# A change to a kernel

A Trainium2 kernel in raw Bass. Each change is traced through the code before it is run; then its result is given, and at the end why.

## The inputs

From the reference program:

~~~python
kernel_name = 'mk_lm_tower_d1_tok_ids4096_r4_e9ab71'
~~~

The reference program's inputs, by name, type and shape:

~~~text
x: int32 [16, 1024]
L0_tok_wte: float32 [1025, 64]
L0_tok_w1: float32 [1024, 64]
L0_tok_b1: float32 [64]
L0_tok_w2: float32 [64, 1024]
L0_tok_b2: float32 [1024]
L0_ffn_W: float32 [1024, 1024]
L0_ffn_bias: float32 [1024]
L0_ffn_A: float32 [16, 16, 1024]
L0_ffn_Bf: float32 [16, 1024, 16]
L0_ffn_coeffs: float32 [16]
L0_ffn_scales: float32 [16]
~~~

## The kernel

This version passes the check below. Parts that the changes do not touch are left out, as marked.

~~~python
import numpy as np
import concourse.bass as bass
from concourse import mybir
from concourse.alu_op_type import AluOpType as ALU
from contextlib import ExitStack
F32 = mybir.dt.float32
F32R = mybir.dt.float32r
I32 = mybir.dt.int32
U32 = mybir.dt.uint32
ACT = mybir.ActivationFunctionType
AX = mybir.AxisListType
P = 128
NSEQ, T, L = 16, 1024, 1024
E = 64
J = 16
VOCAB = 1024
NT = T // P
NE, R = 16, 16
ER = NE * R
KC = L // P
HALF = T // 2
EPS = 1e-5
GAP = 112.0
TOPK = 6
PAD = J
SPAN = PAD + T
XW = 32
NX = 8
def ge(eng, sem, count):
    if not isinstance(count, int) or count > 0:
        eng.wait_ge(sem, count)
def wait_alone(eng, sem, count, passed):
    eng.wait_ge(sem, count)
    if not isinstance(count, int):
        eng.sem_inc(passed, 1)
def tower_kernel(nc, ids, wte, w1, b1, w2, b2, wT, bias, aT, bfT, coeffs, scales,
                 ident, dft, idft, acf, lags, out, force_general=False):
    ctx = ExitStack()
    with ctx:
        def sb(name, shape, dt=F32):
            return ctx.enter_context(nc.sbuf_tensor(name, shape, dt))
        def ps(name, shape):
            return ctx.enter_context(nc.psum_tensor(name, shape, F32))
        def sem(name):
            return ctx.enter_context(nc.semaphore(name))
        xbar_twice = nc.dram_tensor("xbar_twice", (2 * L,), F32, kind="Internal").ap()
# ... lines 47 to 57 left out
        w_hi = sb("w_hi", [P, L], F32R)
        w_lo = sb("w_lo", [P, L], F32R)
# ... lines 60 to 72 left out
        u_hi = [sb(f"u_hi{p}", [P, T], F32R) for p in range(2)]
        u_lo = [sb(f"u_lo{p}", [P, T], F32R) for p in range(2)]
        xT = [sb(f"xT{p}", [P, NT // 2 * P], F32R) for p in range(2)]
        a_sb = [sb(f"a_sb{p}", [P, NT]) for p in range(2)]
        mean_sb = [sb(f"mean_sb{p}", [P, NT]) for p in range(2)]
# ... lines 78 to 96 left out
        obuf = sb("obuf", [P, 4, 2, L])
# ... lines 98 to 117 left out
        def hankel(c):
            tile = (P * c + 512) > L
            return lagged[tile][:, P * c - 512 * tile:P * c - 512 * tile + 512]
        g_hT = odd[:, 0:T]
        o_ps = ps("o_ps", [P, 4, 512])
# ... lines 123 to 126 left out
        def tiles_of(seq, odd_tiles):
            return seq.rearrange("p (j two n) -> p j two n", two=2, n=P)[:, :, odd_tiles, :]
        def pair_bank(bank, odd_tiles):
            return bank[E * odd_tiles:E * odd_tiles + E, :].rearrange("p (j n) -> p j n", n=P)
        def y_view(hh):
            return (mix_ps, sum_ps)[hh][:, 0:4 * (E + 3)].rearrange("p (j two n) -> p j two n", j=2, two=2)
        def in_pairs(rows):
            if len(rows.shape) == 2:
                return rows.rearrange("p (two j) -> p j two", two=2)
            return rows.rearrange("p (two j) n -> p j two n", two=2)
# ... lines 137 to 176 left out
        et_lo_kept = sem("et_lo_kept")
        et_top_kept = sem("et_top_kept")
        et_back_kept = sem("et_back_kept")
        conv_done = sem("conv_done")
        odd_kept = sem("odd_kept")
        shifts_added = sem("shifts_added")
        tanh_done = sem("tanh_done")
        h_done = sem("h_done")
        h_ready = sem("h_ready")
        h_saved = sem("h_saved")
        y_done = sem("y_done")
        prod_ready = sem("prod_ready")
        quad_ready = sem("quad_ready")
        var_ready = sem("var_ready")
        cert_step = sem("cert_step")
        scal_step = sem("scal_step")
        u_ready = sem("u_ready")
        x_step = sem("x_step")
        x_ready = sem("x_ready")
        h_hi_kept = sem("h_hi_kept")
        h_lo_kept = sem("h_lo_kept")
        ut_done = sem("ut_done")
        hi_kept = sem("hi_kept")
        lo_kept = sem("lo_kept")
        xt_done = sem("xt_done")
        xt_kept = sem("xt_kept")
        o_done = sem("o_done")
        oa_kept = sem("oa_kept")
        ov_kept = sem("ov_kept")
        stored = [sem(f"stored{q}") for q in range(4)]
        v_dve = sem("v_dve")
        v_pool = sem("v_pool")
        flag_set = sem("flag_set")
        g_pe, g_dve, g_act, g_pool = sem("g_pe"), sem("g_dve"), sem("g_act"), sem("g_pool")
        g_link = sem("g_link")
        pool_passed, sp_passed, dve_passed = (
            sem(f"{eng}_passed") for eng in ("pool", "sp", "dve"))
        g_table_in, g_stored = sem("g_table_in"), sem("g_stored")
        out_pairs = out.rearrange("s (q i p) o -> (s q) p i o", i=2, p=P)
        out_tiles = out.rearrange("s (i p) o -> (s i) p o", p=P)
        FIRST = 4
        def in_step(k, g, u):
            return isinstance(g, int) and 2 * g + u == k
        def steps(eng, step, after_step0, after_step1):
            for k in range(FIRST):
                step(k // 2, k % 2, True, k >= 1, k >= 2)
                if k == 0:
                    after_step0()
                if k == 1:
                    after_step1()
            with eng.Fori(FIRST // 2, NSEQ // 2) as g:
                step(g, 0, True, True, True)
                step(g, 1, True, True, True)
            for k in range(NSEQ, NSEQ + 2):
                step(k // 2, k % 2, False, k <= NSEQ, True)
        block = ctx.enter_context(nc.Block())
        @block.sync
        def _(sp):
            def load_wT(c):
                sp.dma_start(wT_sb[:, c:c + 2, :], wT[P * c:P * (c + 2), :].rearrange("(c p) n -> p c n", p=P)).then_inc(wT_in[c // 2], 16)
            def row_in(n, row):
                sp.dma_start(extra[n:n + 1, :].bitcast(F32), row.bitcast(F32)).then_inc(row0_in, 16)
# ... lines 239 to 253 left out
                width = L - P * n
                sp.dma_start(lagged[n][:, 0:width].bitcast(F32), bass.AP(xbar_twice.tensor, 512 * n + 1, [[1, P], [1, width]])).then_inc(hankel_in, 16)
            sp.wait_ge(base_hi_set, 2)
            sp.wait_ge(base_lo_set, 2)
            for n, row in ((0, b_hi), (1, b_lo), (5, bias_hi), (6, bias_lo), (7, bias_hi)):
                row_in(n, row)
            sp.wait_ge(g_hi_set, 2)
            for n in (2, 4):
                row_in(n, g_hi)
            sp.wait_ge(g_lo_set, 2)
            row_in(3, g_lo)
            sp.wait_ge(row0_in, 16 * NX)
            for i in range(1, 4):
                sp.dma_start(extra[XW * i:XW * i + NX, :].bitcast(F32), extra[0:NX, :].bitcast(F32)).then_inc(rows_in, 16)
            def step(g, u, front, mid, back):
                if back:
                    c = 2 * (g - 1) + u
                    last = not front and not mid
                    for q in range(3 if last else 4):
                        sp.wait_ge(oa_kept, NT * c + 2 * q + 2)
                        sp.wait_ge(ov_kept, NT * c + 2 * q + 2)
                        sp.dma_start(out_pairs[bass.ds(4 * c + q, 1)].rearrange("a p i o -> (a p) i o"),
                                     obuf[:, q, :, :]).then_inc(stored[q], 16)
                    if last:
                        sp.wait_ge(oa_kept, NT * c + 7)
                        sp.wait_ge(ov_kept, NT * c + 7)
                        sp.dma_start(out_tiles[NT * c + 6], obuf[:, 3, 0, :]).then_inc(stored[3], 16)
                        sp.wait_ge(oa_kept, NT * c + 8)
                        sp.dma_start(out_tiles[NT * c + 7][:, 0:512], obuf[:, 3, 1, 0:512]).then_inc(stored[3], 16)
                        sp.wait_ge(ov_kept, NT * c + 8)
                        sp.dma_start(out_tiles[NT * c + 7][:, 512:L], obuf[:, 3, 1, 512:L]).then_inc(stored[3], 16)
            steps(sp, step, lambda: None, lambda: None)
            for q in range(4):
                sp.wait_ge(stored[q], 16 * (NSEQ + 2 * (q == 3)))
            sp.wait_ge(flag_set, 1)
            need = sp.value_load(flag[0:1, 0:1], min_val=0, max_val=1)
            table = obuf[:, :, :, :].rearrange("p a b n -> p (a b) n")
            with sp.If(need != 0):
                with sp.Fori(0, NSEQ * NT) as t:
                    for n, (src, used, count) in enumerate((
                            (dft, g_dve, 10 * t + 1), (acf, g_pe, 11 * t + 4), (lags, g_pe, 11 * t + 5),
                            (dft, g_dve, 10 * t + 5), (idft, g_pe, 11 * t + 7), (wT, g_pe, 11 * t + 8))):
                        sp.wait_ge(used, count)
                        dst, rows = (table[:, 0, :], src) if n == 2 else (table, src.rearrange("(c p) n -> p c n", p=P))
                        sp.dma_start(dst, rows).then_inc(g_table_in, 16)
                        wait_alone(sp, g_table_in, 96 * t + 16 * n + 16, sp_passed)
                    sp.wait_ge(g_dve, 10 * t + 10)
                    sp.dma_start(out_tiles[bass.ds(t, 1)].rearrange("a p o -> (a p) o"), g_hT[:, :]).then_inc(g_stored, 16)
                    wait_alone(sp, g_stored, 16 * t + 16, sp_passed)
        @block.gpsimd
        def _(pool):
            def gather(s, p, uses):
                ge(pool, et_done, uses)
                pool.tensor_copy(idx_now[p][:, :], ids_sb[:, bass.ds(NT * s, NT)]).then_inc(idx_ready, 1)
                wait_alone(pool, idx_ready, s + 1, pool_passed)
            def gather_rows(p, i):
                pool.indirect_dma_start(
                    gathered[p][:, i, :], None, wte,
                    bass.IndirectOffsetOnAxis(ap=idx_now[p][:, i:i + 1].bitcast(U32), axis=0),
                ).then_inc(rows_gathered[p], 16)
            pool.memset(x_row[:, :, :, :].bitcast(F32), 0.0)
# ... lines 315 to 322 left out
            for i in range(NT):
                gather_rows(0, i)
            def step(g, u, front, mid, back, last=False):
                a, b = 2 * g + u, 2 * g + u - 1
                more = front and not last
                if in_step(1, g, u):
                    pool.wait_ge(half_set, 1)
                    pool.tensor_scalar(minus_half[:, :], minus_half[:, :], 1.0, -0.5, ALU.mult, ALU.add).then_inc(half_set, 1)
                if more:
                    gather(a + 1, 1 - u, a)
                    for i in range(3):
                        gather_rows(1 - u, i)
                if mid:
                    pb = 1 - u
                    wait_alone(pool, var_ready, b + 1, pool_passed)
                    pool.tensor_scalar(var_eps[:, :], var[:, :], 1.0, EPS, ALU.mult, ALU.add).then_inc(scal_step, 1)
                    wait_alone(pool, scal_step, 7 * b + 1, pool_passed)
                    if in_step(1, g, u):
                        pool.wait_ge(half_set, 2)
                    pool.tensor_tensor(inv_std[:, :], var_eps[:, :], minus_half[:, :], ALU.pow).then_inc(scal_step, 1)
                    wait_alone(pool, scal_step, 7 * b + 2, pool_passed)
                    pool.tensor_scalar(a_sb[pb][:, :], inv_std[:, :], 1.0, None, ALU.add).then_inc(scal_step, 1)
                    wait_alone(pool, scal_step, 7 * b + 3, pool_passed)
                    pool.tensor_tensor(a_sq[:, :], a_sb[pb][:, :], a_sb[pb][:, :], ALU.mult).then_inc(scal_step, 1)
                    wait_alone(pool, scal_step, 7 * b + 4, pool_passed)
                    pool.tensor_tensor(var2[:, :], a_sq[:, :], var[:, :], ALU.mult).then_inc(scal_step, 1)
                    wait_alone(pool, scal_step, 7 * b + 5, pool_passed)
                    pool.tensor_scalar(var2_eps[:, :], var2[:, :], 1.0, EPS, ALU.mult, ALU.add).then_inc(scal_step, 1)
                    wait_alone(pool, scal_step, 7 * b + 6, pool_passed)
                    pool.tensor_tensor(beta[:, :], var2_eps[:, :], minus_half[:, :], ALU.pow).then_inc(scal_step, 1)
# ... lines 353 to 378 left out
        def _(act):
# ... lines 380 to 383 left out
            act.dma_start(pad_col[:, :], wte[VOCAB:VOCAB + 1, :].rearrange("a e -> e a")).then_inc(pad_in, 16)
            act.dma_start(bias_row[:, :], bias).then_inc(bias_in, 16)
            act.dma_start(er_ld[:, 0:2], coeffs).then_inc(small_in, 16)
            act.dma_start(er_ld[:, 2:4], scales).then_inc(small_in, 16)
# ... lines 388 to 394 left out
            nc.scalar.copy(shift_hi[:, :, :], w1_ld).then_inc(shift_hi_set, 1)
            nc.scalar.copy(w_hi[0:E + 1, :], w2c[:, :]).then_inc(base_hi_set, 1)
            act.wait_ge(bias_in, 16)
            nc.scalar.copy(bias_hi, bias_row[:, :]).then_inc(base_hi_set, 1)
            act.wait_ge(pad_conv_done, 1)
            nc.scalar.copy(odd[0:E, 0:1], conv_ps[0:E, 0:1]).then_inc(pad_conv_kept, 1)
            def tile_out(c, pc, i):
                q = i // 2
                if i % 2 == 0:
                    ge(act, stored[q], 16 * c)
                act.wait_ge(o_done, NT * c + i + 1)
                nc.scalar.activation(obuf[:, q, i % 2, 0:512], o_ps[:, 2 * (i % 2), :], ACT.Identity,
                                     bias=mean_sb[pc][:, i:i + 1], scale=a_sb[pc][:, i:i + 1]).then_inc(oa_kept, 1)
            def step(g, u, front, mid, back):
                a, b, c = 2 * g + u, 2 * g + u - 1, 2 * (g - 1) + u
                pb = 1 - u
                def keep_et_hi():
                    act.wait_ge(et_done, a + 1)
                    for odd_tiles in range(2):
                        nc.scalar.copy(tiles_of(et_hl[u][0:E, PAD:SPAN], odd_tiles),
                                       pair_bank(et_ps, odd_tiles)).then_inc(et_hi_kept, 1)
                def keep_et_back():
                    act.wait_ge(et_hi_kept, 2 * a + 2)
                    nc.scalar.copy(et_hh[u][E:P, PAD + 8:PAD + 8 + T], et_hl[u][0:E, PAD:SPAN].bitcast(F32)).then_inc(et_back_kept, 1)
                def keep_odd(hh):
                    act.wait_ge(conv_done, 2 * a + hh + 1)
                    ge(act, shifts_added, 2 * a + hh)
                    n = HALF - hh
                    nc.scalar.copy(odd[0:E, HALF * hh + 1:HALF * hh + 1 + n], conv_ps[E:P, 0:n]).then_inc(odd_kept, 1)
                def take_tanh(hh):
                    act.wait_ge(shifts_added, 2 * a + hh + 1)
                    rows = slice(E * hh, E * (hh + 1))
                    nc.scalar.activation(hT[u][rows, 0:HALF], hT[u][rows, 0:HALF], ACT.Tanh,
                                         bias=b1_col[rows, 0:1]).then_inc(tanh_done, 1)
                def keep_h_hi(n):
                    act.wait_ge(tanh_done, 2 * b + 2)
                    dst, src = ((u_hi[pb][0:E, 0:HALF], hT[pb][0:E, 0:HALF]), (hT[pb][E:P, HALF:T].bitcast(F32R), hT[pb][E:P, 0:HALF]),
                                (u_hi[pb][0:E, HALF:T], hT[pb][E:P, 0:HALF]))[n]
                    nc.scalar.copy(dst, src).then_inc(h_hi_kept, 1)
                def keep_h_rows():
                    act.wait_ge(h_done, b + 1)
                    ge(act, h_saved, b)
                    nc.scalar.copy(in_pairs(h_row[:, :, 0:E]),
                                   sum_ps[:, :].rearrange("p (j two e) -> p j two e", two=2, e=E)).then_inc(h_ready, 1)
                if mid and not front:
                    keep_h_rows()
                if back:
                    tile_out(c, u, 0)
                if mid and front and not in_step(1, g, u):
                    keep_h_rows()
                if front:
# ... lines 446 to 459 left out
                if in_step(1, g, u):
                    act.wait_ge(row0_in, 16 * 5)
                    act.wait_ge(g_done, 1)
                    nc.scalar.copy(w_hi[E:P, :], o_ps[0:E, 0:2, :].rearrange("p a n -> p (a n)")).then_inc(g_hi_set, 1)
                    nc.scalar.copy(g_hi, o_ps[E:E + 1, 0:2, :].rearrange("p a n -> p (a n)")).then_inc(g_hi_set, 1)
                if front:
                    keep_odd(0)
                if mid and not front:
                    keep_h_hi(0)
                if back:
                    tile_out(c, u, 4)
                if front:
                    take_tanh(0)
                if mid and not front:
                    keep_h_hi(1)
                if back:
                    tile_out(c, u, 5)
                if mid and not front:
                    keep_h_hi(2)
                if back and not front and not mid:
                    tile_out(c, u, 6)
                if front and not in_step(1, g, u):
                    keep_odd(1)
                if mid:
                    act.wait_ge(ut_done, b + 1)
                    for odd_tiles in range(2):
                        nc.scalar.copy(tiles_of(u_hi[pb][E:P, :], odd_tiles), pair_bank(sum_ps, odd_tiles)).then_inc(hi_kept, 1)
                    act.wait_ge(xt_done, b + 1)
                    nc.scalar.copy(xT[pb][:, :], et_ps[:, :]).then_inc(xt_kept, 1)
                if in_step(1, g, u):
                    keep_odd(1)
                if front:
                    take_tanh(1)
                if back and (front or mid):
                    tile_out(c, u, 6)
                if back:
                    tile_out(c, u, 7)
            steps(act, step, lambda: None, lambda: None)
            act.wait_ge(flag_set, 1)
            need = act.value_load(flag[0:1, 0:1], min_val=0, max_val=1)
            with act.If(need != 0):
                with act.Fori(0, NSEQ * NT) as t:
                    act.wait_ge(g_pe, 11 * t + 1)
                    nc.scalar.copy(g_hT[0:E + 1, 0:P], mix_ps[0:E + 1, 0:P]).then_inc(g_act, 1)
                    act.wait_ge(g_pe, 11 * t + 3)
                    nc.scalar.copy(hT[1][:, :], o_ps[:, 2:4, :].rearrange("p a n -> p (a n)")).then_inc(g_act, 1)
                    act.wait_ge(g_pe, 11 * t + 4)
                    spec = gathered[0][:, :, :].rearrange("p i n -> p (i n)")
                    nc.scalar.copy(spec, o_ps[:, 0:2, :].rearrange("p a n -> p (a n)"))
                    nc.scalar.activation(gathered[1][:, :, :].rearrange("p i n -> p (i n)"),
                                         o_ps[:, 0:2, :].rearrange("p a n -> p (a n)"), ACT.Square).then_inc(g_act, 1)
                    act.wait_ge(g_dve, 10 * t + 4)
                    nc.scalar.activation(g_row[:, 16:16 + TOPK], g_row[:, 8:8 + TOPK], ACT.Exp, bias=g_row[:, 3:4],
                                         accum_out=g_row[:, 2:3]).then_inc(g_act, 1)
                    act.wait_ge(g_pe, 11 * t + 6)
                    nc.scalar.copy(hT[1][:, :], o_ps[:, 2:4, :].rearrange("p a n -> p (a n)")).then_inc(g_act, 1)
                    act.wait_ge(g_pe, 11 * t + 7)
                    nc.scalar.copy(gathered[1][:, :, :].rearrange("p i n -> p (i n)"),
                                   o_ps[:, 0:2, :].rearrange("p a n -> p (a n)")).then_inc(g_act, 1)
                    act.wait_ge(g_pe, 11 * t + 9)
                    nc.scalar.copy(hT[1][:, :], o_ps[:, 2:4, :].rearrange("p a n -> p (a n)")).then_inc(g_act, 1)
        @block.vector
        def _(dve):
            nc.vector.memset(hbar[E:E + 1, :], 1.0).then_inc(ones_set, 1)
            nc.vector.memset(moments_two[:, :], 0.0).then_inc(blocks_zeroed, 1)
# ... lines 525 to 559 left out
            nc.vector.tensor_reduce(odd_sum[:, :], w1_ld[0:E].rearrange("p (j two) n -> p two n j", two=2)[:, 1], AX.X,
                                    ALU.add).then_inc(odd_sum_set, 1)
            dve.wait_ge(mom_done, 4)
            dve.wait_ge(w2T_kept, 2)
            nc.vector.tensor_tensor(prod[:, :, :], w2cT, o_ps[:, 3, 0:E + 1].unsqueeze(1).to_broadcast([P, KC, E + 1]),
                                    ALU.mult).then_inc(xbar_step, 1)
            dve.wait_ge(xbar_step, 1)
            nc.vector.tensor_reduce(xbar_col[:, :], prod[:, :, :], AX.X, ALU.add).then_inc(mom_kept, 1)
            dve.wait_ge(mom_kept, 4)
            nc.vector.tensor_copy(xbar_col_r[:, :], xbar_col[:, :]).then_inc(xbar_step, 1)
            def tile_out(c, pc, i):
                q = i // 2
                if i % 2 == 0:
                    ge(dve, stored[q], 16 * c)
                dve.wait_ge(o_done, NT * c + i + 1)
                nc.vector.tensor_scalar(obuf[:, q, i % 2, 512:L], o_ps[:, 2 * (i % 2) + 1, :], a_sb[pc][:, i:i + 1],
                                        mean_sb[pc][:, i:i + 1], ALU.mult, ALU.add).then_inc(ov_kept, 1)
            def keep_xbar_rows():
                dve.wait_ge(mom_done, 5)
                nc.vector.tensor_copy(xbar_rows, o_ps[0:KC, 2, 2 * P:3 * P]).then_inc(mom_kept, 1)
            def keep_xa():
                dve.wait_ge(small_in, 32)
                nc.vector.tensor_tensor(er_w[:, :], er_ld[:, 0:2], er_ld[:, 2:4], ALU.mult).then_inc(xa_kept, 1)
                dve.wait_ge(xa_done, 1)
                nc.vector.tensor_copy(xa_sb, sum_ps[0:E + 1, 0:ER]).then_inc(xa_kept, 1)
            def least_gap():
                dve.wait_ge(acf_done, 1)
                nc.vector.reduce_max(verdict[0:1, 1:2], conv_ps[0:1, :], AX.X).then_inc(acf_kept, 1)
                dve.wait_ge(acf_kept, 1)
                nc.vector.scalar_tensor_tensor(verdict[0:1, 2:3], mix_ps[0:1, 3 * P:3 * P + 1], 1.0 - 1.0 / 512, verdict[0:1, 1:2],
                                               ALU.mult, ALU.subtract).then_inc(acf_kept, 1)
            def base_lo_halves():
                dve.wait_ge(base_hi_set, 2)
                nc.vector.tensor_tensor(w_lo[0:E + 1, :], w2c[:, :], w_hi[0:E + 1, :].bitcast(F32), ALU.subtract).then_inc(base_lo_set, 1)
                nc.vector.tensor_tensor(bias_lo, bias_row[:, :], bias_hi.bitcast(F32), ALU.subtract).then_inc(base_lo_set, 1)
            gw = o_ps[0:E, 0:2, :].rearrange("p a n -> p (a n)")
            gb = o_ps[E:E + 1, 0:2, :].rearrange("p a n -> p (a n)")
            def g_lo_halves():
                dve.wait_ge(row0_in, 16 * 5)
                dve.wait_ge(g_hi_set, 1)
                nc.vector.tensor_tensor(w_lo[E:P, :], gw, w_hi[E:P, :].bitcast(F32), ALU.subtract).then_inc(g_lo_set, 1)
                dve.wait_ge(g_hi_set, 2)
                nc.vector.tensor_tensor(g_lo, gb, g_hi.bitcast(F32), ALU.subtract).then_inc(g_lo_set, 1)
            def give_verdict():
                dve.wait_ge(v_pool, 1)
                nc.vector.scalar_tensor_tensor(verdict[0:1, 5:6], verdict[0:1, 0:1], 4.0 * L, verdict[0:1, 4:5], ALU.mult,
                                               ALU.add).then_inc(v_dve, 1)
                dve.wait_ge(v_dve, 2)
                nc.vector.tensor_scalar(verdict[0:1, 6:7], verdict[0:1, 2:3], 0.98, -2 * GAP * EPS, ALU.mult,
                                        ALU.add).then_inc(v_dve, 1)
                dve.wait_ge(v_dve, 3)
                nc.vector.tensor_tensor(verdict[0:1, 7:8], verdict[0:1, 5:6], verdict[0:1, 6:7], ALU.is_le).then_inc(v_dve, 1)
                dve.wait_ge(v_dve, 4)
                scale, shift = (0.0, 1.0) if force_general else (-1.0, 1.0)
                nc.vector.tensor_scalar(flag[:, :], verdict[0:1, 7:8], scale, shift, ALU.mult, ALU.add).then_inc(flag_set, 1)
            def step(g, u, front, mid, back):
                a, b, c = 2 * g + u, 2 * g + u - 1, 2 * (g - 1) + u
                pb = 1 - u
                if not front and not mid:
                    dve.wait_ge(cert_step, 3 * NSEQ)
                    nc.vector.reduce_max(verdict[:, 3:4], cert_max[:, :], AX.X).then_inc(v_dve, 1)
                def keep_et_lo():
                    for odd_tiles in range(2):
                        dve.wait_ge(et_hi_kept, 2 * a + odd_tiles + 1)
                        hi, lo = (tiles_of(et_hl[u][r:r + E, PAD:SPAN], odd_tiles) for r in (0, E))
                        nc.vector.tensor_tensor(lo, pair_bank(et_ps, odd_tiles), hi.bitcast(F32), ALU.subtract).then_inc(et_lo_kept, 1)
                def keep_et_top():
                    dve.wait_ge(et_hi_kept, 2 * a + 2)
                    nc.vector.tensor_copy(et_hh[u][0:E, PAD:SPAN], et_hl[u][0:E, PAD:SPAN].bitcast(F32)).then_inc(et_top_kept, 1)
                def add_shifts(hh):
                    dve.wait_ge(odd_kept, 2 * a + hh + 1)
                    cols = slice(HALF * hh, HALF * (hh + 1))
                    nc.vector.tensor_tensor(hT[u][E * hh:E * hh + E, 0:HALF], conv_ps[0:E, :], odd[0:E, cols],
                                            ALU.add).then_inc(shifts_added, 1)
                def variance(hh):
                    dve.wait_ge(h_ready, b + 1)
                    dve.wait_ge(y_done, 2 * b + hh + 1)
                    y, pairs = y_view(hh), slice(2 * hh, 2 * hh + 2)
                    products = prod[:, 4 * hh:4 * hh + 4, :].rearrange("p (j two) n -> p j two n", two=2)
                    nc.vector.tensor_tensor(products, y[:, :, :, 0:E + 1], in_pairs(h_row)[:, pairs], ALU.mult).then_inc(prod_ready, 1)
                    nc.vector.tensor_scalar(in_pairs(mean_sb[pb][:, :])[:, pairs], y[:, :, :, E + 1], last_moments[:, 1:2],
                                            None, ALU.add)
                    nc.vector.tensor_scalar(in_pairs(lin[:, :])[:, pairs], y[:, :, :, E + 2], last_moments[:, 2:3], None, ALU.add)
                    dve.wait_ge(prod_ready, 2 * b + hh + 1)
                    nc.vector.tensor_reduce(in_pairs(quad[:, :])[:, pairs], products, AX.X, ALU.add).then_inc(quad_ready, 1)
                def both(col):
                    return col[:, :].unsqueeze(2).to_broadcast([P, NT, 2])
                def scale_h():
                    dve.wait_ge(scal_step, 7 * b + 7)
                    nc.vector.tensor_tensor(bh_row, h_row[:, :, 0:E],
                                            beta[:, :].unsqueeze(2).to_broadcast([P, NT, E]), ALU.mult).then_inc(u_ready, 1)
                    nc.vector.reciprocal(inv_a[:, :], a_sb[pb][:, :]).then_inc(x_step, 1)
                    nc.vector.tensor_copy(x_row[:, :, :, 2:4], both(beta).unsqueeze(3).to_broadcast([P, NT, 2, 2])).then_inc(x_step, 1)
                    dve.wait_ge(x_step, 3 * b + 1)
# ... lines 654 to 671 left out
                if mid:
                    variance(1)
                    dve.wait_ge(quad_ready, 2 * b + 2)
                    nc.vector.tensor_scalar(var[:, :], quad[:, :], last_moments[:, 0:1], None, ALU.add).then_inc(var_ready, 1)
                if front and back:
                    keep_et_lo()
# ... lines 678 to 687 left out
                if mid:
# ... lines 689 to 691 left out
                    nc.vector.scalar_tensor_tensor(cert[:, :], lin[:, :], -8.0 * L, cert[:, :], ALU.mult,
                                                   ALU.add).then_inc(cert_step, 1)
                    dve.wait_ge(cert_step, 3 * b + 2)
                    nc.vector.tensor_tensor(cert_max[:, :], cert_max[:, :], cert[:, :], ALU.max).then_inc(cert_step, 1)
                def keep_h_lo(hh):
                    dve.wait_ge(h_hi_kept, 3 * b + 1 + hh)
                    if hh == 0:
                        nc.vector.tensor_tensor(u_lo[pb][0:E, 0:HALF], hT[pb][0:E, 0:HALF], u_hi[pb][0:E, 0:HALF].bitcast(F32),
                                                ALU.subtract).then_inc(h_lo_kept, 1)
                    else:
                        nc.vector.tensor_tensor(u_lo[pb][0:E, HALF:T], hT[pb][E:P, 0:HALF], hT[pb][E:P, HALF:T],
                                                ALU.subtract).then_inc(h_lo_kept, 1)
                if mid and front:
# ... lines 705 to 710 left out
                    add_shifts(0)
                if back:
                    tile_out(c, u, 4)
                if not front and not mid:
                    least_gap()
                    give_verdict()
                if mid and not front:
                    keep_h_lo(0)
                if back:
                    tile_out(c, u, 5)
                if mid and not front:
                    keep_h_lo(1)
                if mid and not in_step(1, g, u):
                    scale_h()
                if back and not front and not mid:
                    tile_out(c, u, 6)
                if front and not in_step(1, g, u):
                    add_shifts(1)
                if mid:
                    for odd_tiles in range(2):
                        dve.wait_ge(hi_kept, 2 * b + odd_tiles + 1)
                        nc.vector.tensor_tensor(tiles_of(u_lo[pb][E:P, :], odd_tiles), pair_bank(sum_ps, odd_tiles),
                                                tiles_of(u_hi[pb][E:P, :], odd_tiles).bitcast(F32), ALU.subtract).then_inc(lo_kept, 1)
                if in_step(1, g, u):
                    add_shifts(1)
                if back and (front or mid):
                    tile_out(c, u, 6)
                if back:
                    tile_out(c, u, 7)
            def after_step0():
                dve.wait_ge(xa_kept, 1)
                dve.wait_ge(xa_done, 2)
                for n in range(2):
                    nc.vector.tensor_scalar(xaT_sb[:, n, :], mix_ps[:, (E + 1) * n:(E + 1) * (n + 1)], er_w[:, n:n + 1],
                                            None, ALU.mult).then_inc(xa_kept, 1)
            steps(dve, step, after_step0, lambda: None)
            dve.wait_ge(flag_set, 1)
            need = dve.value_load(flag[0:1, 0:1], min_val=0, max_val=1)
            with dve.If(need != 0):
                ab0, ab1 = hT[0][:, :], hT[1][:, :]
                rows = u_rows[:, 0:L]
                spec_x, spec_w = (gathered[n][:, :, :].rearrange("p i n -> p (i n)") for n in range(2))
                left, right = (o_ps[:, n:n + 2, :].rearrange("p a n -> p (a n)") for n in (0, 2))
                lag_row = obuf[:, 0, 0, :]
                LINKS = 26
                with dve.Fori(0, NSEQ * NT) as t:
                    count = [0]
                    def link(ins):
                        count[0] += 1
                        ins.then_inc(g_link, 1)
                        wait_alone(dve, g_link, LINKS * t + count[0], dve_passed)
                    def variance_eps(src, col):
                        for n in range(2):
                            last = nc.vector.bn_stats(g_stats[:, 6 * n:6 * n + 6], src[:, 512 * n:512 * (n + 1)])
                        link(last)
                        link(nc.vector.bn_aggr(g_mv[:, :], g_stats[:, :]))
                        nc.vector.tensor_scalar(g_row[:, col:col + 1], g_mv[:, 1:2], EPS, None, ALU.add).then_inc(g_dve, 1)
                    link(nc.vector.tensor_copy(prod[:, 0, 0:E], h_all[:, bass.ds(E * t, E)]))
                    nc.vector.memset(prod[:, 0, E:E + 1], 1.0).then_inc(g_dve, 1)
                    dve.wait_ge(g_pe, 11 * t + 2)
                    variance_eps(left, 0)
                    link(nc.vector.tensor_copy(g_row[:, 6:7], sum_ps[:, 0:1]))
                    link(nc.vector.tensor_scalar(rows, left, g_row[:, 6:7], None, ALU.add))
                    dve.wait_ge(g_pool, 2 * t + 1)
                    nc.vector.tensor_scalar(ab0, left, g_mv[:, 0:1], g_row[:, 1:2], ALU.subtract, ALU.mult).then_inc(g_dve, 1)
# ... lines 776 to 787 left out
                    for n in range(1, TOPK):
                        link(nc.vector.tensor_scalar(left, lag_row, g_row[:, 24 + n:25 + n], g_row[:, 16 + n:17 + n],
                                                     ALU.is_equal, ALU.mult))
                        add = nc.vector.tensor_tensor(ab0, ab0, left, ALU.add)
                        if n < TOPK - 1:
                            link(add)
                    add.then_inc(g_dve, 1)
                    dve.wait_ge(g_act, 7 * t + 6)
                    h_ = L // 2
# ... lines 797 to 800 left out
                    link(nc.vector.tensor_tensor(left[:, h_:L], xc, ws, ALU.mult))
                    nc.vector.tensor_tensor(ab0[:, 0:h_], ab0[:, 0:h_], left[:, 0:h_], ALU.add)
                    link(nc.vector.tensor_tensor(ab0[:, h_:L], ab0[:, h_:L], left[:, h_:L], ALU.subtract))
                    nc.vector.tensor_tensor(ab0[0:1, 0:P], xc[0:1, 0:P], wc[0:1, 0:P], ALU.mult)
# ... lines 805 to 815 left out
                    dve.wait_ge(g_pe, 11 * t + 11)
                    nc.vector.tensor_tensor(g_hT[:, :], rows, left, ALU.add).then_inc(g_dve, 1)
                    dve.wait_ge(g_stored, 16 * t + 16)
                    assert count[0] == LINKS, count
        @block.tensor
        def _(pe):
# ... lines 822 to 828 left out
            def weight_product(c, halves):
                if c % 2 == 0:
                    pe.wait_ge(wT_in[c // 2], 16)
                for n in halves:
                    mm(o_ps[0:E + 1, n, :], w2cT[:, c, :], wT_sb[:, c, 512 * n:512 * (n + 1)], start=(c == 0), stop=False)
            def xa_product(first, end):
                pe.wait_ge(aT_in, 16)
                for c in range(first, end):
                    last = mm(sum_ps[0:E + 1, 0:ER], w2cT[:, c, :], aT_sb[:, c, :], start=(c == 0), stop=(c == KC - 1))
                return last
# ... lines 839 to 845 left out
            pe.wait_ge(ones_set, 1)
            mm(o_ps[0:E + 1, 3, P:P + 1], moments[:, 0:E + 1], hbar[:, 0:1], start=True, stop=True).then_inc(mom_done, 1)
            weight_product(0, (1,))
            pe.wait_ge(mom_kept, 2)
            mm(o_ps[:, 2, P:P + 1], hbar[:, :], moments[:, E + 2:E + 3], start=True, stop=True)
            mm(o_ps[:, 2, P + 1:P + 4], hbar[E:E + 1, :], moments[E:E + 1, E:E + 3], start=True, stop=True).then_inc(mom_done, 1)
            tr(o_ps[:, 3, 0:E + 1], hbar[:, :], ident_sb[0:E + 1, 0:E + 1]).then_inc(mom_done, 1)
            xa_product(0, KC // 2)
            pe.wait_ge(odd_sum_set, 1)
            pe.wait_ge(pad_in, 16)
            mm(conv_ps[0:E, 0:1], odd_sum[:, :], pad_col[:, :], start=True, stop=True).then_inc(pad_conv_done, 1)
            def xbar_by_rows():
                pe.wait_ge(mom_kept, 4)
                tr(o_ps[0:KC, 2, 2 * P:3 * P], xbar_col[:, :], ident_sb[:, :]).then_inc(mom_done, 1)
            def xa_by_columns():
                pe.wait_ge(xa_kept, 2)
                for n in range(2):
                    last = tr(mix_ps[:, (E + 1) * n:(E + 1) * (n + 1)], xa_sb[:, P * n:P * (n + 1)], ident_sb[0:E + 1, 0:E + 1])
                last.then_inc(xa_done, 1)
            def low_rank_products():
                pe.wait_ge(bfT_in, 16)
                for e in range(2):
                    for n in range(2):
                        last = mm(o_ps[0:E + 1, n, :], xaT_sb[:, e, :], bfT_sb[:, e, 512 * n:512 * (n + 1)], start=False, stop=(e == 1))
                last.then_inc(g_done, 1)
            def xbar_correlation():
                pe.wait_ge(hankel_in, 32)
                pe.wait_ge(xbar_step, 2)
                pe.wait_ge(shifts_added, 2 * NSEQ)
                for c in range(KC):
                    mm(conv_ps[0:1, :], xbar_col_r[:, c:c + 1], hankel(c), start=(c == 0), stop=(c == KC - 1))
                for c in range(KC):
                    last = mm(mix_ps[0:1, 3 * P:3 * P + 1], xbar_col[:, c:c + 1], xbar_col[:, c:c + 1], start=(c == 0), stop=(c == KC - 1))
                last.then_inc(acf_done, 1)
            def step(g, u, front, mid, back):
                a, b, c = 2 * g + u, 2 * g + u - 1, 2 * (g - 1) + u
                pb = 1 - u
                def main_products(i):
                    cols = slice(P * i, P * (i + 1))
                    factors = ((u_hi[u][:, cols], w_hi), (u_lo[u][:, cols], w_hi), (u_hi[u][:, cols], w_lo))
                    for n in range(2):
                        for f, (lhsT, rhs) in enumerate(factors):
                            last = mm(o_ps[:, 2 * (i % 2) + n, :], lhsT, rhs[:, 512 * n:512 * (n + 1)],
                                      start=(i % 2 == 0 and f == 0), stop=(i % 2 == 1 and f == len(factors) - 1))
                    return last
                def even_tile(q):
                    if q == 0:
                        pe.wait_ge(h_hi_kept, 3 * c + 3)
                        pe.wait_ge(h_lo_kept, 2 * c + 2)
                        pe.wait_ge(hi_kept, 2 * c + 2)
                        pe.wait_ge(lo_kept, 2 * c + 2)
                        pe.wait_ge(xt_kept, c + 1)
                    ge(pe, oa_kept, NT * c + 2 * q - 1)
                    ge(pe, ov_kept, NT * c + 2 * q - 1)
                    main_products(2 * q)
                def four_rank_terms(q):
                    if q == 0 and in_step(2, g, u):
                        pe.wait_ge(rows_in, 48)
                    ge(pe, oa_kept, NT * c + 2 * q)
                    ge(pe, ov_kept, NT * c + 2 * q)
                    for k in range(4):
                        rows = slice(XW * k, XW * k + NX)
                        ins = mm(o_ps[:, k, :], xT[u][rows, P * q:P * (q + 1)], extra[rows, 512 * (k % 2):512 * (k % 2 + 1)],
                                 start=(k >= 2), stop=(k < 2))
                        if k == 1:
                            ins.then_inc(o_done, 1)
                def odd_tile(q):
                    main_products(2 * q + 1).then_inc(o_done, 1)
                def transpose_scaled():
                    pe.wait_ge(u_ready, b + 1)
                    for j in range(NT // 2):
                        last = tr(sum_ps[:, P * j:P * (j + 1)], bh_row[:, 2 * j:2 * j + 2, :].rearrange("p i e -> p (i e)"),
                                  ident_sb[:, :])
                    last.then_inc(ut_done, 1)
                    pe.wait_ge(x_ready, b + 1)
                    ge(pe, et_lo_kept, 2 * (a + front))
                    for q in range(NT // 2):
                        last = tr(et_ps[:, P * q:P * (q + 1)],
                                  x_row[:, 2 * q:2 * q + 2, :, :].bitcast(F32).rearrange("p i d x -> p (i d x)"), ident_sb[:, :])
                    last.then_inc(xt_done, 1)
                def transpose_rows():
                    pe.wait_ge(rows_gathered[u], 16 * NT * (g + 1))
                    ge(pe, et_lo_kept, 2 * a)
                    ge(pe, xt_kept, a - 1)
                    for j in range(NT // 2):
                        last = tr(et_ps[:, P * j:P * (j + 1)],
                                  gathered[u][:, 2 * j:2 * j + 2, :].rearrange("p i e -> p (i e)"), ident_sb[:, :])
                    last.then_inc(et_done, 1)
                def transpose_h():
                    ge(pe, hi_kept, 2 * b)
                    ge(pe, lo_kept, 2 * b)
                    pe.wait_ge(tanh_done, 2 * b + 2)
                    for j in range(NT // 2):
                        last = tr(sum_ps[:, P * j:P * (j + 1)], hT[pb][:, P * j:P * (j + 1)], ident_sb[:, :])
                    last.then_inc(h_done, 1)
                def moments_of(hh):
                    if hh == 0 and in_step(1, g, u):
                        pe.wait_ge(xa_kept, 4)
                    if hh == 1:
                        pe.wait_ge(h_ready, b + 1)
                    bank, width = (mix_ps, sum_ps)[hh], 2 * (E + 3)
                    for n in range(2):
                        col = P * (2 * hh + n)
                        last = mm(bank[:, width * n:width * (n + 1)], hT[pb][:, col:col + P], moments_two[:, :], start=True, stop=True)
                    last.then_inc(y_done, 1)
                def conv_half(hh):
# ... lines 952 to 959 left out
                    for m in range(J // 2):
                        mm(conv_ps[:, :], shift_hi[:, 2 * m:2 * m + 2, :], et_hl[u][:, col - 2 * m:col - 2 * m + HALF],
                           start=(m == 0), stop=False)
                    if hh == 0:
                        pe.wait_ge(et_top_kept, a + 1)
                        pe.wait_ge(et_back_kept, a + 1)
                    for m in range(J // 4):
                        last = mm(conv_ps[:, :], shift_lo[:, 2 * m:2 * m + 2, :], et_hh[u][:, col - 2 * m:col - 2 * m + HALF],
                                  start=False, stop=(m == J // 4 - 1))
                    last.then_inc(conv_done, 1)
                if in_step(0, g, u):
# ... lines 971 to 980 left out
                if in_step(1, g, u):
# ... lines 982 to 992 left out
                    return
                if mid and not front:
                    transpose_h()
                    moments_of(0)
# ... lines 997 to 1017 left out
                    moments_of(0)
                if front:
                    transpose_rows()
                if back:
                    odd_tile(0)
                if mid:
                    moments_of(1)
                if back:
                    even_tile(1)
                    four_rank_terms(1)
                    odd_tile(1)
                if front:
                    conv_half(0)
                if back:
                    even_tile(2)
                    four_rank_terms(2)
                    odd_tile(2)
                if back and not front:
                    even_tile(3)
                    four_rank_terms(3)
                if front:
                    conv_half(1)
                if mid:
                    transpose_scaled()
                if back and front:
                    even_tile(3)
                    four_rank_terms(3)
                if back:
                    odd_tile(3)
            def after_step1():
                pe.wait_ge(g_hi_set, 2)
                pe.wait_ge(g_lo_set, 2)
            pe.wait_ge(blocks_set, 2)
            steps(pe, step, lambda: None, after_step1)
            pe.wait_ge(flag_set, 1)
            need = pe.value_load(flag[0:1, 0:1], min_val=0, max_val=1)
            with pe.If(need != 0):
                ab0, ab1 = hT[0][:, :], hT[1][:, :]
                spec_w = gathered[1][:, :, :].rearrange("p i n -> p (i n)")
                left, right = (o_ps[:, n:n + 2, :].rearrange("p a n -> p (a n)") for n in (0, 2))
                table = obuf[:, :, :, :].rearrange("p a b n -> p (a b) n")
                def transpose_all():
                    for c in range(KC):
                        last = tr(right[:, P * c:P * (c + 1)], ab0[:, P * c:P * (c + 1)], ident_sb[:, :])
                    last.then_inc(g_pe, 1)
                def spectrum():
                    for m in range(KC):
                        for c in range(KC):
                            last = mm(left[:, P * m:P * (m + 1)], table[:, c, P * m:P * (m + 1)], ab1[:, P * c:P * (c + 1)],
                                      start=(c == 0), stop=(c == KC - 1))
                    last.then_inc(g_pe, 1)
                def rows_from(dst, lhsT):
                    for n in range(2):
                        for c in range(KC):
                            last = mm(dst[:, 512 * n:512 * (n + 1)], lhsT[:, P * c:P * (c + 1)], table[:, c, 512 * n:512 * (n + 1)],
                                      start=(c == 0), stop=(c == KC - 1))
                    last.then_inc(g_pe, 1)
                with pe.Fori(0, NSEQ * NT) as t:
                    pe.wait_ge(g_dve, 10 * t + 1)
                    tr(mix_ps[0:E + 1, 0:P], prod[:, 0, :], ident_sb[:, :]).then_inc(g_pe, 1)
                    pe.wait_ge(g_act, 7 * t + 1)
                    for n in range(2):
                        mm(left[:, 512 * n:512 * (n + 1)], g_hT[0:E + 1, 0:P], w2c[:, 512 * n:512 * (n + 1)], start=True, stop=True)
                    mm(sum_ps[:, 0:1], g_hT[0:E + 1, 0:P], w2mean[:, :], start=True, stop=True).then_inc(g_pe, 1)
                    pe.wait_ge(g_dve, 10 * t + 3)
                    transpose_all()
# ... lines 1084 to 1100 left out
                    for e in range(2):
                        for c in range(KC):
                            last = mm(sum_ps[:, P * e:P * (e + 1)], aT_sb[:, c, P * e:P * (e + 1)], ab1[:, P * c:P * (c + 1)],
                                      start=(c == 0), stop=(c == KC - 1))
                    last.then_inc(g_pe, 1)
# ... lines 1106 to 1115 left out
def kernel(**inputs):
# ... lines 1117 to 1129 left out
    arrays = {
# ... lines 1131 to 1141 left out
        "lags": np.tile(np.arange(L, dtype=np.float32), (P, 1)),
# ... lines 1143 to 1145 left out
    args = {n: nc.dram_tensor(f"in_{n}", v.shape, mybir.dt.from_np(v.dtype), kind="ExternalInput").ap()
            for n, v in arrays.items()}
    out = nc.dram_tensor("out", (NSEQ, T, L), F32, kind="ExternalOutput").ap()
# ... lines 1149 to 1152 left out
~~~

## The check

Each version is built for the chip and then run in the instruction-level simulator with its race detector on. The run must end, and the outputs must be finite and agree with the reference within bounds. A version can fail by a data race, a semaphore race, a deadlock, NaN or inf, wrong values, a read of memory that it has not written, or a refusal by the build. The simulator fills memory that was never written with NaN and refuses most reads of bytes that still belong to an earlier tile.

## Change 1, to the kernel above

~~~diff
--- before.py
+++ after.py
@@ -201,6 +201,7 @@
         xt_done = sem("xt_done")
         xt_kept = sem("xt_kept")
         o_done = sem("o_done")
+        last_half_done = sem("last_half_done")
         oa_kept = sem("oa_kept")
         ov_kept = sem("ov_kept")
         stored = [sem(f"stored{q}") for q in range(4)]
@@ -278,8 +279,6 @@
                         sp.wait_ge(oa_kept, NT * c + 7)
                         sp.wait_ge(ov_kept, NT * c + 7)
                         sp.dma_start(out_tiles[NT * c + 6], obuf[:, 3, 0, :]).then_inc(stored[3], 16)
-                        sp.wait_ge(oa_kept, NT * c + 8)
-                        sp.dma_start(out_tiles[NT * c + 7][:, 0:512], obuf[:, 3, 1, 0:512]).then_inc(stored[3], 16)
                         sp.wait_ge(ov_kept, NT * c + 8)
                         sp.dma_start(out_tiles[NT * c + 7][:, 512:L], obuf[:, 3, 1, 512:L]).then_inc(stored[3], 16)
             steps(sp, step, lambda: None, lambda: None)
@@ -492,8 +491,14 @@
                     take_tanh(1)
                 if back and (front or mid):
                     tile_out(c, u, 6)
-                if back:
+                if back and (front or mid):
                     tile_out(c, u, 7)
+                if back and not front and not mid:
+                    act.wait_ge(last_half_done, 1)
+                    nc.scalar.activation(obuf[:, 3, 1, 0:512], o_ps[:, 2, :], ACT.Identity, bias=mean_sb[u][:, 7:8],
+                                         scale=a_sb[u][:, 7:8]).then_inc(oa_kept, 1)
+                    act.wait_ge(oa_kept, NT * c + 8)
+                    act.dma_start(out_tiles[NT * c + 7][:, 0:512], obuf[:, 3, 1, 0:512]).then_inc(stored[3], 16)
             steps(act, step, lambda: None, lambda: None)
             act.wait_ge(flag_set, 1)
             need = act.value_load(flag[0:1, 0:1], min_val=0, max_val=1)
@@ -909,6 +914,11 @@
                                  start=(k >= 2), stop=(k < 2))
                         if k == 1:
                             ins.then_inc(o_done, 1)
+                def last_tile():
+                    for n in range(2):
+                        for f, (lhsT, rhs) in enumerate(((u_hi[u], w_hi), (u_lo[u], w_hi), (u_hi[u], w_lo))):
+                            last = mm(o_ps[:, 2 + n, :], lhsT[:, 7 * P:T], rhs[:, 512 * n:512 * (n + 1)], start=False, stop=(f == 2))
+                        last.then_inc((last_half_done, o_done)[n], 1)
                 def odd_tile(q):
                     main_products(2 * q + 1).then_inc(o_done, 1)
                 def transpose_scaled():
@@ -1042,7 +1052,9 @@
                 if back and front:
                     even_tile(3)
                     four_rank_terms(3)
-                if back:
+                if back and not front and not mid:
+                    last_tile()
+                elif back:
                     odd_tile(3)
             def after_step1():
                 pe.wait_ge(g_hi_set, 2)
~~~

### Trace

1. Hunks in order.
   - Semaphore list: one new name, `last_half_done`.
   - SP, last step: the wait on `oa_kept` at `NT * c + 8` and the DMA of `obuf[:, 3, 1, 0:512]` go.
   - ACT, step end: `tile_out(c, u, 7)` is limited to `front or mid`. The last step instead waits `last_half_done`, activates bank 2 of `o_ps` into `obuf[:, 3, 1, 0:512]`, waits `oa_kept`, and issues the removed DMA itself on `stored[3]`.
   - PE: a new `last_tile`, writing banks 2 and 3 of `o_ps` and incrementing `last_half_done` and `o_done`.
   - PE, step end: `last_tile()` replaces `odd_tile(3)` when neither `front` nor `mid` holds.

2. Which steps take the new path? `steps` runs k = 0..3, then the `Fori`, then k = 16 and 17 with `step(k // 2, k % 2, False, k <= NSEQ, True)`.
   - k = 2, 3 and the loop have `front` True, so they keep `tile_out(c, u, 7)` and `odd_tile(3)`.
   - k = 16 has `mid` True and also keeps both.
   - k = 17 alone has both False: g = 8, u = 1, c = 2*7 + 1 = 15.
   ACT and PE use the same condition, and SP's `last = not front and not mid` agrees. So `last_half_done` is incremented once and waited for once, at 1.

3. Does `last_tile` compute what `odd_tile(3)` did? The old call was `main_products(7)`: columns 896:1024, banks 2 + n, `start=False` because 7 % 2 is 1, stop at f == 2, factors hi·hi, lo·hi, hi·lo. The new code slices `lhsT[:, 7 * P:T]`, which is 896:1024, with the same banks, factor order and flags. Before it, `four_rank_terms(3)` issues k = 2 and 3 with `start=True` into banks 2 and 3. At k = 17 that call comes from `if back and not front`, so each bank is opened before `last_tile` adds to it. Both groups lie in separate banks, so neither clears the other's written-bits. The values are unchanged.

4. Counts on `o_done`. `four_rank_terms(3)` brings it to 120 + 7 = 127. `last_tile` increments it once, at n = 1, giving 128. DVE waits `NT * c + i + 1` = 128 for tile 7 and then reads bank 3, `o_ps[:, 2 * 1 + 1, :]`. That is the bank whose last matmul carries the increment, so the read is covered.

5. ACT reads bank 2 after `last_half_done` reaches 1. Could PE still be writing that bank? The increment sits on the third n = 0 matmul, and the Trainium skill's TensorE page states that matmuls start and complete in program order. The remaining three matmuls write bank 3. The PSUM page makes a collision a matter of one bank and quadrant, and 2 differs from 3. DVE's tile 7 also reads bank 3, while tile 6 uses banks 0 and 1. No later PE write to bank 2 is printed before the fallback. There `left` waits for `g_act`, which ACT raises only after its earlier instructions, and `right` is written only later in that same PE sequence. No bank conflict remains.

6. Operands of the new activation. `mean_sb[u][:, 7:8]` and `a_sb[u][:, 7:8]` are what `tile_out(c, u, 7)` used with pc = u and i = 7. ACT has already used those buffers for tiles 0 to 6 of this sequence. The output is fp32 SBUF, legal for ACT.

7. Is the `obuf` slot free? The old `tile_out(c, u, 7)` had no `stored` wait of its own, since 7 is odd; tile 6 carries `ge(act, stored[q], 16 * c)`. In the last step tile 6 is issued by `if back and not front and not mid: tile_out(c, u, 6)`, waiting `stored[3]` at 240, the sum of fifteen stores. The new write follows on the same engine and touches columns that SP's tile 6 DMA, `obuf[:, 3, 0, :]`, does not read.

8. Is the DMA ordered after the activation? `oa_kept` is 127 after tile 6 and 128 after the new activation; `act.wait_ge(oa_kept, NT * c + 8)` asks for 128. c is a Python integer here. The activation carries the only increment from 127 to 128, so the wait means its data has landed. The source is SBUF and ACT issues DMAs elsewhere in this code, so the operand and queue are legal.

9. Counts on `stored[3]`. The last step now adds 16 from SP's tile 6, 16 from SP's right half and 16 from ACT's left half: 240 + 48 = 288. SP's final wait is `16 * (NSEQ + 2 * (q == 3))` = 16 * 18 = 288. All three must land before it passes, in whatever order they complete. The drain thus still covers the moved DMA, and SP's fallback DMAs into `table` come after it.

10. Two queues now increment one semaphore: can a wait be met by the wrong increments? The waits left are ACT's at 240, DVE's at 240 and SP's at 288.
    - ACT's wait precedes its DMA in program order.
    - DVE's wait is in tile 6. `last_tile` waits for no DVE tile 6: `four_rank_terms(3)` asks only `ov_kept` 126, which is tile 5. So ACT's DMA is not ordered after DVE's wait, whereas SP's tile 6 DMA is, through `ov_kept` 127.
    - Can those 16 stand in for an unfinished earlier store? ACT itself has passed `stored[3]` at 240 before issuing, so all fifteen earlier stores had landed. The new increment is ordered behind every one of them, and 240 has only one meaning.
    The DMA page's warning about two in-flight DMAs sharing a semaphore concerns intermediate values; the only wait above 240 is for the full sum.

11. The removed SP wait. `oa_kept` at 128 guarded only the moved left-half DMA. SP's right-half DMA reads `obuf[:, 3, 1, 512:L]`, written by DVE and guarded by `ov_kept` 128, which stays. The DRAM halves 0:512 and 512:L are disjoint.

12. Deadlock? PE's `last_tile` waits for nothing new. ACT needs `last_half_done` from PE, then its own `oa_kept`; SP needs ACT's DMA only at the final drain. `flag_set` comes from DVE before its tile 5. No cycle forms. One more semaphore is small growth; the total cannot be formed because lines are left out. The left-out parts of `step` and `conv_half` are not edited.

13. Weighing. No certain fault appears. The riskiest new access is ACT's increment of `stored[3]` beside DVE's wait at 240, closed by `ge(act, stored[q], 16 * c)` in ACT's tile 6. Next is the read of bank 2 while PE fills bank 3, closed by the increment on the last n = 0 matmul. The forecast is a pass, with some residual risk in how strictly the detector judges the shared semaphore.

Verdict before the run: it passes the check (chance of passing: 86 in 100).

### Result

The version passed the check. It also gave the right result on a Trainium2 chip.

## Why change 1 passed

A near version failed with a data race:

~~~text
PsumBankConflict: PSUM bank conflict (core 0): Activation READ(o_ps) and the earlier DVE READ(o_ps) both use PSUM bank 3, partitions 0-31, and nothing orders them: the earlier instruction is DVE instruction #602 and engine Activation is only synchronized with DVE instructions through #600.
[cut]
~~~

From that version to this one (the hunks that bear on the fault; 2 others are left out):

~~~diff
--- before.py
+++ after.py
@@ -498,12 +497,7 @@
                     act.wait_ge(last_half_done, 1)
                     nc.scalar.activation(obuf[:, 3, 1, 0:512], o_ps[:, 2, :], ACT.Identity, bias=mean_sb[u][:, 7:8],
-                                         scale=a_sb[u][:, 7:8]).then_inc(last_kept, 1)
-                    act.wait_ge(last_kept, 1)
+                                         scale=a_sb[u][:, 7:8]).then_inc(oa_kept, 1)
+                    act.wait_ge(oa_kept, NT * c + 8)
                     act.dma_start(out_tiles[NT * c + 7][:, 0:512], obuf[:, 3, 1, 0:512]).then_inc(stored[3], 16)
-                    act.wait_ge(o_done, NT * c + 8)
-                    nc.scalar.activation(obuf[:, 3, 1, 768:L], o_ps[:, 3, 256:512], ACT.Identity, bias=mean_sb[u][:, 7:8],
-                                         scale=a_sb[u][:, 7:8]).then_inc(last_kept, 1)
-                    act.wait_ge(last_kept, 2)
-                    act.dma_start(out_tiles[NT * c + 7][:, 768:L], obuf[:, 3, 1, 768:L]).then_inc(stored[3], 16)
             steps(act, step, lambda: None, lambda: None)
             act.wait_ge(flag_set, 1)
@@ -747,10 +741,6 @@
                 if back and (front or mid):
                     tile_out(c, u, 6)
-                if back and (front or mid):
+                if back:
                     tile_out(c, u, 7)
-                if back and not front and not mid:
-                    dve.wait_ge(o_done, NT * c + 8)
-                    nc.vector.tensor_scalar(obuf[:, 3, 1, 512:768], o_ps[:, 3, 0:256], a_sb[u][:, 7:8], mean_sb[u][:, 7:8],
-                                            ALU.mult, ALU.add).then_inc(ov_kept, 1)
             def after_step0():
                 dve.wait_ge(xa_kept, 1)
~~~

The place most easily broken is `o_ps` bank 3, where the last tile is split between two engines. Here the split falls on a bank boundary. ACT reads only `o_ps[:, 2, :]`, after `last_half_done`, whose increment sits on PE's last matmul into bank 2. DVE alone reads bank 3, through `tile_out(c, u, 7)`, after `o_done` reaches 128.

The near version cut bank 3 itself. After `o_done` 128, ACT read `o_ps[:, 3, 256:512]` and DVE read `o_ps[:, 3, 0:256]`, with no wait between the two engines. The columns are disjoint, but the bank and partitions are the same. The message reports two READs of bank 3, partitions 0-31, with Activation synchronized with DVE only through #600 and the DVE read at #602. The message does not name the lines, but ACT's read of `o_ps[:, 3, 256:512]` is the only ACT read of bank 3 that the diff removes, and the version without it passed.

The deciding rule comes from the message and the Trainium skill's PSUM page alike. That page counts ScalarE and VectorE reads of one bank and quadrant as a collision, disjoint columns included.

The moved DMA also holds: `act.wait_ge(oa_kept, NT * c + 8)` orders it behind its source, and 240 + 3 * 16 = 288 matches SP's final wait.

The trace in hindsight. The forecast was right. Step 5 decided it: ACT's bank 2 against bank 3 for PE and DVE, by the bank-and-quadrant rule. Step 4 supports it by showing that DVE's read follows the matmul that finishes bank 3. Recounted: c = 15, `o_done` 127 then 128, `oa_kept` 128, `stored[3]` 240 then 288.

The result settles the doubt of steps 10 and 13: the checker accepts ACT's increment of `stored[3]` unordered with DVE's wait at 240, which ACT's own wait at 240 precedes. Step 12 noted that the semaphore total could not be formed. The chip gave the right result too.

To carry over. When a change divides the evacuation of one PSUM tile between ScalarE and VectorE, check that the cut falls on a bank or quadrant boundary or that a wait orders the two reads; disjoint columns of one bank and quadrant still collide, reads included.
